# A change to a kernel

A Trainium2 kernel in Tile for eight cores. Each change is traced through the code before it is run; then its result is given, and at the end why.

## The inputs

From the reference program:

~~~python
kernel_name = 'mk_early_fusion_d1_tok_img768_r4_190628'
~~~

The reference program's inputs, by name, type and shape, before any split over the cores:

~~~text
x: bfloat16 [16, 3, 224, 224]
txt: bfloat16 [16, 128, 192]
L0_tok_W: bfloat16 [192, 3, 16, 16]
L0_tok_b: bfloat16 [192]
L0_attn_Wq: bfloat16 [12, 192, 16]
L0_attn_bq: bfloat16 [12, 16]
L0_attn_Wk: bfloat16 [12, 192, 16]
L0_attn_bk: bfloat16 [12, 16]
L0_attn_Wv: bfloat16 [12, 192, 16]
L0_attn_bv: bfloat16 [12, 16]
L0_attn_Wo: bfloat16 [192, 192]
L0_attn_bo: bfloat16 [192]
L0_ffn_router_w: bfloat16 [8, 192]
L0_ffn_w1: bfloat16 [8, 192, 768]
L0_ffn_b1: bfloat16 [8, 768]
L0_ffn_w2: bfloat16 [8, 768, 192]
L0_ffn_b2: bfloat16 [8, 192]
~~~

## The kernel

This version passes the check below.

~~~python
from concourse import bass, mybir
from concourse.masks import make_identity
from concourse.libnrt import PhysicalAddress, get_dma_mask_from_physical, logical_to_physical_core_id
from concourse.kernels.custom_comms.operand import DstId, remote_transfer
F = mybir.dt.float32
B = mybir.dt.bfloat16
AF = mybir.ActivationFunctionType
OP = mybir.AluOpType
AX = mybir.AxisListType
NB = 2
TP = 108
NT = 3
S = 324
D = 192
H = 12
NE = 8
FF = 768
C = 128
EPS = 1e-5
SUM_LO = 1e-30
SUM_HI = 1e30
NARM = 512
PIECES = ((0, (0, 1, 2)), (1, (0,)), (1, (1, 2)))
NWARM = 11
NHEAT = 5
def input_shard_spec():
    m = ("core_a", "core_b", "hbm")
    return {"x": (m, None, None, None), "txt": (m, None, None)}
def as_ap(t):
    return t[(slice(None),) * len(t.shape)]
def drain(*gens):
    for g in gens:
        for _ in g:
            pass
def weave(main, side, lead, n=1):
    i = 0
    for _ in main:
        i += 1
        if i > lead:
            for _ in range(n):
                next(side, None)
    drain(side)
def kernel(tc, ins, outs):
    nc = tc.nc
    x, txt, out = ins["x"], ins["txt"], outs[0]
    sb = tc.sbuf_pool(name="const", bufs=1)
    wk = tc.sbuf_pool(name="work", bufs=2)
    ps = tc.psum_pool(name="ps", bufs=2)
    pd = tc.psum_pool(name="pd", bufs=2)
    pb = tc.psum_pool(name="pb", bufs=2)
    dr = tc.tile_pool(name="dr", bufs=1, space=bass.MemoryType.DRAM)
    with sb as sb, wk as wk, ps as ps, pb as pb, pd as pd, dr as dr:
        def mm():
            return ps.tile([128, 512], F, name="mm")
        def mmb():
            return ps.tile([128, 1024], B, name="mm")
        def dn():
            return pd.tile([128, 512], F, name="dn")
        def dnb():
            return pd.tile([128, 1024], B, name="dn")
        def big():
            return pb.tile([128, 2, 512], F, name="big")
        ident = sb.tile([128, 128], B, name="ident")
        iota = sb.tile([128, 128], F, name="iota")
        pid1 = sb.tile([128, 1], F, name="pid1")
        iob = sb.tile([128, 128], B, name="iob")
        tri = sb.tile([128, 128], B, name="tri")
        ones = sb.tile([128, 128], B, name="ones")
        warm = sb.tile([128, 512], B, name="warm")
        R = [sb.tile([TP, NT, NE], F, name=f"R{b}") for b in range(NB)]
        Wt = [sb.tile([TP, NT, NE], F, name=f"Wt{b}") for b in range(NB)]
        Z2 = [sb.tile([TP, NT, D], B, name=f"Z2{b}") for b in range(NB)]
        H1 = [sb.tile([TP, NT, D], F, name=f"H1{b}") for b in range(NB)]
        SM = [sb.tile([TP, 3, NT, 4], F, name=f"SM{b}") for b in range(NB)]
        flags = [sb.tile([1, 1 + NE], mybir.dt.int32, name=f"flags{b}") for b in range(NB)]
        alarm = sb.tile([1, 1], mybir.dt.int32, name="alarm")
        preload = sb.tile([1, 1], F, name="preload")
        nhalf = sb.tile([128, NT], F, name="nhalf")
        padb = sb.tile([128, 1], F, name="padb")
        xs = sb.tile([48, NB, 3136], B, name="xs")
        xr = sb.tile([128, NB, 8, S], B, name="xr")
        W = sb.tile([96, 2, 768], B, name="W")
        T = sb.tile([128, NB, NT, D], B, name="T")
        Wp = sb.tile([128, 8, D], B, name="Wp")
        def heat(n):
            for _ in range(n):
                p = mm()
                nc.tensor.matmul(p[:, :], lhsT=ones[:], rhs=warm[:], start=True, stop=True)
        def load_x(b, engs):
            for c in range(3):
                engs[c].dma_start(out=xs[16 * c:16 * c + 16, b].rearrange("p (g w) -> p g w", g=14),
                                  in_=x[b, c].rearrange("(g p) w -> p g w", p=16))
        load_x(0, [nc.sync, nc.sync, nc.scalar])
        nc.scalar.dma_start(out=W[:], in_=as_ap(ins["L0_tok_W"]).rearrange("(k e) c a b -> e k (c a b)", k=2))
        nc.gpsimd.iota(iota[:], pattern=[[1, 128]], base=1, channel_multiplier=0, allow_small_or_imprecise_dtypes=True)
        nc.gpsimd.iota(pid1[:], pattern=[[0, 1]], base=1, channel_multiplier=1, allow_small_or_imprecise_dtypes=True)
        nc.vector.memset(warm[:], 1.0)
        nc.vector.memset(ones[:], 1.0)
        nc.vector.tensor_scalar(out=ident[:], in0=iota[:], scalar1=pid1[:, 0:1], scalar2=None, op0=OP.is_equal)
        nc.vector.memset(nhalf[:], -0.5)
        nc.scalar.activation(preload[:], nhalf[0:1, 0:1], AF.Exp)
        heat(NWARM)
        nc.vector.memset(xr[32:64, 0], 0.0)
        nc.vector.memset(xr[0:112, 0, :, 196:S], 0.0)
        nc.vector.memset(Wp[32:64], 0.0)
        nc.gpsimd.memset(xr[0:112, 1, :, 196:S], 0.0)
        nc.gpsimd.memset(xr[32:64, 1, :, 0:196], 0.0)
        load_x(1, [nc.sync] * 3)
        nc.vector.tensor_copy(out=padb[:], in_=ident[:, 16:17])
        for rows, ts in ((slice(0, 65), slice(0, 3)), (slice(65, 66), slice(0, 1))):
            n, m = rows.stop - rows.start, ts.stop
            for b in range(NB):
                nc.sync.dma_start(out=T[rows, b, ts, :],
                                  in_=ins["L0_tok_b"][:].unsqueeze(0).unsqueeze(0).to_broadcast([n, m, D]))
        for b in range(NB):
            nc.sync.dma_start(out=T[65:66, b, 1:3, :].rearrange("p t d -> p (t d)"),
                              in_=txt[b, 0:2, :].rearrange("t d -> (t d)").unsqueeze(0))
        nc.sync.dma_start(out=T[66:108].rearrange("p b t d -> p b (t d)"),
                          in_=txt[:, 2:128, :].rearrange("b (p t) d -> p b (t d)", t=3))
        wq = [sb.tile([97, 2, H, 16], B, name="wc" + n) for n in "qkv"]
        for n, w in zip("qkv", wq):
            for k in range(2):
                nc.sync.dma_start(out=w[0:96, k],
                                  in_=ins["L0_attn_W" + n][:, 96 * k:96 * k + 96, :].rearrange("h d e -> d h e"))
            nc.sync.dma_start(out=w[96:97, 0], in_=ins["L0_attn_b" + n][:].unsqueeze(0))
        zT = [sb.tile([128, 2, S], B, name=f"zT{b}") for b in range(NB)]
        z2s = [sb.tile([97, 2, NE, C], B, name=f"z2s{b}") for b in range(NB)]
        vp = [sb.tile([TP, NT, H, 32], B, name=f"vp{b}") for b in range(NB)]
        outb = [sb.tile([128, len(ts) * D], B, name=f"outb{i}") for i, (_, ts) in enumerate(PIECES)]
        every = [sb.tile([128, 8, len(ts) * D], B, name=f"every{i}") for i, (_, ts) in enumerate(PIECES)]
        def outp(b, t):
            for i, (pb_, ts) in enumerate(PIECES):
                if pb_ == b and t in ts:
                    return outb[i][0:TP, D * (t - ts[0]):D * (t - ts[0]) + D]
        wp = [sb.tile([128, 2, H, 32], B, name="wp" + n) for n in "qk"]
        wo = sb.tile([128, 3, D], B, name="wo")
        for i in range(2):
            nc.gpsimd.memset(wp[i][:], 0.0)
        for b in range(NB):
            nc.gpsimd.memset(zT[b][96:128], 0.0)
            nc.gpsimd.memset(zT[b][96:97, 0, :], 1.0)
        nc.gpsimd.memset(vp[0][:], 0.0)
        nc.gpsimd.memset(wo[:], 0.0)
        nc.gpsimd.memset(vp[1][:], 0.0)
        for b in range(NB):
            nc.gpsimd.memset(z2s[b][96:97, 0], 1.0)
        for j in range(4):
            nc.sync.dma_start(
                out=wo[32 * j:32 * j + 16],
                in_=as_ap(ins["L0_attn_Wo"]).rearrange("(g j e) d -> j e g d", g=3, j=4)[j])
        nc.sync.dma_start(out=wo[16:17, 0, :], in_=ins["L0_attn_bo"][:].unsqueeze(0))
        rw = sb.tile([96, 2, NE], B, name="rw")
        for k in range(2):
            nc.sync.dma_start(out=rw[:, k], in_=ins["L0_ffn_router_w"][:, 96 * k:96 * k + 96].rearrange("e d -> d e"))
        w1 = sb.tile([97, 2, NE, FF], B, name="w1")
        w2 = sb.tile([128, NE, 6, D], B, name="w2")
        b2b = sb.tile([128, NE, D], B, name="b2b")
        for k in range(2):
            nc.sync.dma_start(out=w1[0:96, k], in_=ins["L0_ffn_w1"][:, 96 * k:96 * k + 96, :].rearrange("e d f -> d e f"))
        nc.sync.dma_start(out=w1[96:97, 0].rearrange("p e f -> p (e f)"),
                          in_=as_ap(ins["L0_ffn_b1"]).rearrange("e f -> (e f)").unsqueeze(0))
        nc.sync.dma_start(out=w2[:].rearrange("p e j d -> p e (j d)"),
                          in_=as_ap(ins["L0_ffn_w2"]).rearrange("e (p j) d -> p e (j d)", j=6))
        nc.sync.dma_start(out=b2b[:].rearrange("p e d -> p (e d)"),
                          in_=as_ap(ins["L0_ffn_b2"]).rearrange("e d -> (e d)").unsqueeze(0).to_broadcast([128, NE * D]))
        def constants2():
            nc.gpsimd.tensor_copy(out=iob[:], in_=iota[:])
            nc.vector.tensor_scalar(out=tri[:], in0=iota[:], scalar1=pid1[:, 0:1], scalar2=None, op0=OP.is_ge)
        def embed_weights():
            last = {}
            for hq in range(2):
                pt = mmb()
                for q in range(4):
                    for half in range(2):
                        for k in range(2):
                            cols = W[:, k, :].rearrange("e (c p) -> e p c", p=16)[:, 4 * hq + q + 8 * half, :]
                            nc.tensor.transpose(pt[64 * half:64 * half + 48, D * q + 96 * k:D * q + 96 * k + 96],
                                                cols, ident[0:96, 0:96])
                for half in range(2):
                    e_ = nc.scalar.copy if hq and half else nc.vector.tensor_copy
                    last[half and hq] = e_(
                        out=Wp[64 * half:64 * half + 48, 4 * hq:4 * hq + 4, :].rearrange("p q d -> p (q d)"),
                        in_=pt[64 * half:64 * half + 48, 0:4 * D])
            return last
        st_h, st_qk, st_v, st_ctx = {}, {}, {}, {}
        def repack(b, half):
            src = xs[:, b].rearrange("p (n q) -> p q n", q=16)
            for q0 in (0, 4):
                if half:
                    nc.scalar.copy(out=xr[64:112, b, q0:q0 + 4, 0:196], in_=src[:, 8 + q0:12 + q0, :])
                else:
                    nc.vector.tensor_copy(out=xr[0:48, b, q0:q0 + 4, 0:196], in_=src[:, q0:q0 + 4, :])
        def embed(b):
            h = sb.tile([TP, NT, D], F, name=f"h{b}")
            st_h[b] = h
            for t in range(NT):
                p = mm()
                for q in range(8):
                    nc.tensor.matmul(p[0:TP, 0:D], lhsT=xr[0:112, b, q].rearrange("p (n t) -> p t n", t=3)[:, t, :],
                                     rhs=Wp[0:112, q, :], start=(q == 0), stop=(q == 7))
                nc.vector.tensor_tensor(out=h[:, t, :], in0=p[0:TP, 0:D], in1=T[0:TP, b, t, :], op=OP.add)
                yield
        def lnorm(h, zT, z=None):
            st = wk.tile([TP, NT, 6], F, name="st")
            mv = wk.tile([TP, NT, 2], F, name="mv")
            for t in range(NT):
                nc.vector.bn_stats(out=st[:, t, :], in_=h[:, t, :])
                nc.vector.bn_aggr(out=mv[:, t, :], in_=st[:, t, :])
            yield
            rs = wk.tile([TP, NT], F, name="rs")
            nc.gpsimd.tensor_scalar(out=rs[:], in0=mv[:, :, 1], scalar1=EPS, scalar2=None, op0=OP.add)
            nc.gpsimd.tensor_tensor(out=rs[:], in0=rs[:], in1=nhalf[0:TP], op=OP.pow)
            yield
            yield
            if z is None:
                z = wk.tile([TP, NT, D], B, name="z")
            for t in range(NT):
                nc.vector.tensor_scalar(out=z[:, t, :], in0=h[:, t, :], scalar1=mv[:, t, 0:1], scalar2=rs[:, t:t + 1],
                                        op0=OP.subtract, op1=OP.mult)
            yield
            yield
            pt = mmb()
            for t in range(NT):
                for k in range(2):
                    nc.tensor.transpose(pt[0:96, S * k + TP * t:S * k + TP * t + TP], z[:, t, 96 * k:96 * k + 96],
                                        ident[0:TP, 0:TP])
            nc.vector.tensor_copy(out=zT[0:96].rearrange("p k s -> p (k s)"), in_=pt[0:96, 0:2 * S])
            yield
        def qkv(b):
            qk = wk.tile([128, 3, 2, S], B, name="qk")
            v = wk.tile([TP, NT, H, 16], F, name="v")
            st_qk[b], st_v[b] = qk, v
            z = zT[b]
            for g in range(3):
                for i in range(2):
                    p = mm()
                    for k in range(2):
                        nc.tensor.matmul(p[:, 0:S], lhsT=wp[i][:, k, 4 * g:4 * g + 4, :].rearrange("p h e -> p (h e)"),
                                         rhs=z[:, k, :], start=(k == 0), stop=(k == 1))
                    e_ = nc.scalar.copy if i == 1 and b == 0 else nc.vector.tensor_copy
                    e_(out=qk[:, g, i], in_=p[:, 0:S])
                yield
            for t in range(NT):
                p = mm()
                for k in range(2):
                    kk = 97 if k == 0 else 96
                    nc.tensor.matmul(p[0:TP, 0:D], lhsT=z[0:kk, k, TP * t:TP * t + TP],
                                     rhs=wq[2][0:kk, k].rearrange("p h e -> p (h e)"), start=(k == 0), stop=(k == 1))
                e_ = nc.vector.tensor_copy if b else nc.scalar.copy
                e_(out=v[:, t].rearrange("p h e -> p (h e)"), in_=p[0:TP, 0:D])
                yield
        def prologue(b):
            yield from lnorm(st_h[b], zT[b])
            yield from qkv(b)
        def attention(b, safe=False):
            qk, v = st_qk[b], st_v[b]
            ctxT = st_ctx[b] = wk.tile([128, 3, S], B, name="ctxT")
            Es, rcs = {}, {}
            def finish(g):
                rc = wk.tile([TP, NT, 4], F, name="rc")
                nc.vector.reciprocal(out=rc[:], in_=rcs[g])
                nc.gpsimd.tensor_tensor(out=vp[b][:, :, 4 * g:4 * g + 4, 0:16], in0=v[:, :, 4 * g:4 * g + 4, :],
                                        in1=rc[:].unsqueeze(3).to_broadcast([TP, NT, 4, 16]), op=OP.mult)
            cps = {}
            def ctx(g, t):
                if t == 0:
                    cps[g] = dn()
                p = cps[g]
                for j in range(4):
                    nc.tensor.matmul(p[32 * j:32 * j + 32, 0:S], lhsT=vp[b][:, t, 4 * g + j, :], rhs=Es[g][:, t, j, :],
                                     start=(t == 0), stop=(t == NT - 1))
                if t < NT - 1:
                    return
                if g == 0:
                    nc.vector.tensor_scalar(out=ctxT[:, g, :], in0=p[:, 0:S], scalar1=padb[:, 0:1], scalar2=None, op0=OP.add)
                else:
                    nc.vector.tensor_copy(out=ctxT[:, g, :], in_=p[:, 0:S])
            for g in range(3):
                E = Es[g] = wk.tile([TP, NT, 4, S], B, name="E")
                sm = rcs[g] = SM[b][:, g]
                for t in range(NT):
                    tiles = []
                    for pr in range(2):
                        p = big()
                        tiles.append(p)
                        for i in range(2):
                            j = 2 * pr + i
                            nc.tensor.matmul(p[0:TP, i, 0:S], lhsT=qk[32 * j:32 * j + 32, g, 1, TP * t:TP * t + TP],
                                             rhs=qk[32 * j:32 * j + 32, g, 0, :], start=True, stop=True)
                    for pr in range(2):
                        p = tiles[pr]
                        if pr:
                            yield
                        if safe:
                            for i in range(2):
                                j = 2 * pr + i
                                nm = wk.tile([TP, 1], F, name="nm")
                                nc.vector.tensor_reduce(out=nm[:], in_=p[0:TP, i, 0:S], axis=AX.X, op=OP.max)
                                nc.vector.tensor_scalar(out=nm[:], in0=nm[:], scalar1=-0.25, scalar2=None, op0=OP.mult)
                                nc.scalar.activation(E[:, t, j, :], p[0:TP, i, 0:S], AF.Exp, bias=nm[:, 0:1], scale=0.25,
                                                     accum_out=sm[:, t, j:j + 1])
                        elif t == 0:
                            for i in range(2):
                                j = 2 * pr + i
                                nc.scalar.activation(E[:, t, j, :], p[0:TP, i, 0:S], AF.Exp, scale=0.25,
                                                     accum_out=sm[:, t, j:j + 1])
                        else:
                            nc.scalar.activation(E[:, t, 2 * pr:2 * pr + 2, :], p[0:TP, :, 0:S], AF.Exp, scale=0.25)
                            for i in range(2):
                                j = 2 * pr + i
                                scr = wk.tile([128, S], B, name="scr")
                                nc.vector.tensor_scalar(out=scr[0:TP], in0=E[:, t, j, :], scalar1=1.0, scalar2=None, op0=OP.mult,
                                                        op1=OP.add, accum_out=sm[:, t, j:j + 1])
                    if g > 0:
                        ctx(g - 1, t)
                    yield
                finish(g)
            for t in range(NT):
                ctx(2, t)
            yield
        st_G, st_mask = {}, {}
        rwD = [dr.tile([2 * NE, S], B, name=f"rwD{b}") for b in range(NB)]
        rwB = [sb.tile([128, 2 * NE, S], B, name="rwB"), xr[:].rearrange("p b q s -> p (b q) s")]
        def pack(b):
            rw_ = wk.tile([TP, NT, 2 * NE], B, name="rw_")
            nc.vector.tensor_copy(out=rw_[:, :, 0:NE], in_=R[b][:])
            nc.vector.tensor_copy(out=rw_[:, :, NE:], in_=Wt[b][:])
            pt = mmb()
            for t in range(NT):
                nc.tensor.transpose(pt[0:2 * NE, TP * t:TP * t + TP], rw_[:, t, :], ident[0:TP, 0:TP])
            rwT = wk.tile([2 * NE, S], B, name="rwT")
            nc.vector.tensor_copy(out=rwT[:], in_=pt[0:2 * NE, 0:S])
            nc.sync.dma_start(out=rwD[b][:], in_=rwT[:])
        def expand(b):
            nc.sync.dma_start(out=rwB[b][:, :, :].rearrange("p e s -> p (e s)"),
                              in_=rwD[b][:].rearrange("e s -> (e s)").unsqueeze(0).to_broadcast([128, 2 * NE * S]))
        def front(b):
            h, ctxT = st_h[b], st_ctx[b]
            h1, z2, r, w = H1[b], Z2[b], R[b], Wt[b]
            for t in range(NT):
                p = mm()
                for g in range(3):
                    nc.tensor.matmul(p[0:TP, 0:D], lhsT=ctxT[:, g, TP * t:TP * t + TP], rhs=wo[:, g, :],
                                     start=(g == 0), stop=(g == 2))
                nc.vector.tensor_tensor(out=h1[:, t, :], in0=p[0:TP, 0:D], in1=h[:, t, :], op=OP.add)
                yield
            z2T = wk.tile([96, 2, S], B, name="z2T")
            yield from lnorm(h1, z2T, z2)
            yield
            p = mm()
            for t in range(NT):
                for k in range(2):
                    nc.tensor.matmul(p[0:TP, NE * t:NE * t + NE], lhsT=z2T[0:96, k, TP * t:TP * t + TP], rhs=rw[:, k, :],
                                     start=(k == 0), stop=(k == 1))
            lg = wk.tile([TP, NT, NE], F, name="lg")
            nc.vector.tensor_copy(out=lg[:].rearrange("p t e -> p (t e)"), in_=p[0:TP, 0:NT * NE])
            top = wk.tile([TP, NT, 8], F, name="top")
            for t in range(NT):
                nc.vector.max(out=top[:, t, :], in_=lg[:, t, :])
            mask = wk.tile([TP, NT, NE], B, name="mask")
            nc.vector.tensor_tensor(out=mask[:], in0=lg[:], in1=top[:, :, 1:2].to_broadcast([TP, NT, NE]), op=OP.is_ge)
            yield
            yield
            st_mask[b] = mask
            pr_ = mm()
            flat = mask[:].rearrange("p t e -> p (t e)")
            nc.tensor.matmul(pr_[0:TP, 0:24], lhsT=tri[0:TP, 0:TP], rhs=flat, start=True, stop=False)
            nc.tensor.matmul(pr_[0:TP, 8:24], lhsT=ones[0:TP, 0:TP],
                             rhs=mask[:, 0:1, :].to_broadcast([TP, 2, NE]), start=False, stop=False)
            nc.tensor.matmul(pr_[0:TP, 16:24], lhsT=ones[0:TP, 0:TP], rhs=mask[:, 1, :], start=False, stop=True)
            ms = wk.tile([TP, NT], F, name="ms")
            nc.vector.tensor_tensor(out=ms[:], in0=top[:, :, 0], in1=top[:, :, 1], op=OP.add)
            df = wk.tile([TP, NT, NE], F, name="df")
            nc.vector.scalar_tensor_tensor(out=df[:], in0=lg[:], scalar=2.0, in1=ms[:].unsqueeze(2).to_broadcast([TP, NT, NE]),
                                           op0=OP.mult, op1=OP.subtract)
            nc.scalar.activation(df[:], df[:], AF.Tanh, scale=0.5)
            nc.vector.tensor_tensor(out=r[:].rearrange("p t e -> p (t e)"), in0=pr_[0:TP, 0:24], in1=flat, op=OP.mult)
            nc.gpsimd.tensor_scalar(out=w[:], in0=df[:], scalar1=0.5, scalar2=0.5, op0=OP.mult, op1=OP.add)
            pack(b)
            expand(b)
            yield
            G = sb.tile([TP, NT, NE, C], B, name="G")
            st_G[b] = G
            for eg in range(2):
                for e in range(4 * eg, 4 * eg + 4):
                    for t in range(NT):
                        e_ = nc.gpsimd if t == 2 and e % 4 else nc.vector
                        e_.tensor_scalar(out=G[:, t, e, :], in0=iob[0:TP, 0:C], scalar1=r[:, t, e:e + 1], scalar2=None,
                                         op0=OP.is_equal)
            yield
            yield
            yield
            for eg in range(2):
                for k in range(2):
                    p = mm()
                    for t in range(NT):
                        nc.tensor.matmul(p[0:96, 0:4 * C], lhsT=z2[:, t, 96 * k:96 * k + 96],
                                         rhs=G[:, t, 4 * eg:4 * eg + 4, :].rearrange("p e c -> p (e c)"),
                                         start=(t == 0), stop=(t == NT - 1))
                    e_ = nc.vector.tensor_copy if k else nc.scalar.copy
                    e_(out=z2s[b][0:96, k, 4 * eg:4 * eg + 4, :].rearrange("p e c -> p (e c)"), in_=p[0:96, 0:4 * C])
                    yield
        def check(bs):
            fl = wk.tile([1, NB, 1 + NE], F, name="fl")
            for b in bs:
                ok = wk.tile([TP, 36], F, name="ok")
                good = wk.tile([TP, 1], F, name="good")
                goodb = wk.tile([TP, 1], B, name="goodb")
                flat = SM[b][:].rearrange("p g t j -> p (g t j)")
                nc.vector.tensor_scalar(out=ok[:], in0=flat, scalar1=SUM_LO, scalar2=None, op0=OP.is_ge)
                nc.vector.scalar_tensor_tensor(out=ok[:], in0=flat, scalar=SUM_HI, in1=ok[:], op0=OP.is_le, op1=OP.mult,
                                               accum_out=good[:])
                nc.vector.tensor_copy(out=goodb[:], in_=good[:])
                p = mm()
                nc.tensor.matmul(p[0:1, 0:1], lhsT=ones[0:TP, 0:1], rhs=goodb[:], start=True, stop=True)
                for t in range(NT):
                    nc.tensor.matmul(p[0:1, 2:2 + NE], lhsT=ones[0:TP, 0:1], rhs=st_mask[b][:, t, :],
                                     start=(t == 0), stop=(t == NT - 1))
                nc.vector.tensor_scalar(out=fl[:, b, 0:1], in0=p[0:1, 0:1], scalar1=-1.0, scalar2=36.0 * TP,
                                        op0=OP.mult, op1=OP.add)
                nc.vector.tensor_copy(out=fl[:, b, 1:], in_=p[0:1, 2:2 + NE])
                nc.vector.tensor_copy(out=flags[b][:], in_=fl[:, b, :])
            if len(bs) < NB:
                return
            most = wk.tile([1, NB, 1], F, name="most")
            nc.vector.tensor_reduce(out=most[:], in_=fl[:, :, 1:], axis=AX.X, op=OP.max)
            nc.vector.tensor_scalar(out=most[:], in0=most[:], scalar1=float(C), scalar2=0.0, op0=OP.subtract, op1=OP.max)
            nc.vector.tensor_tensor(out=most[:], in0=most[:], in1=fl[:, :, 0:1], op=OP.add)
            nc.vector.tensor_tensor(out=alarm[:], in0=most[:, 0], in1=most[:, 1], op=OP.add)
        def window(b, e, wi):
            z2w = wk.tile([97, 2, C], B, name="z2w")
            nc.gpsimd.memset(z2w[96:97, 0], 1.0)
            r2 = wk.tile([TP, NT], F, name="r2")
            nc.vector.tensor_scalar(out=r2[:], in0=R[b][:, :, e], scalar1=float(-C * wi), scalar2=None, op0=OP.add)
            G2 = wk.tile([TP, NT, C], B, name="G2")
            for t in range(NT):
                nc.vector.tensor_scalar(out=G2[:, t, :], in0=iob[0:TP, 0:C], scalar1=r2[:, t:t + 1], scalar2=None, op0=OP.is_equal)
            for k in range(2):
                p = mm()
                for t in range(NT):
                    nc.tensor.matmul(p[0:96, 0:C], lhsT=Z2[b][:, t, 96 * k:96 * k + 96], rhs=G2[:, t, :],
                                     start=(t == 0), stop=(t == NT - 1))
                nc.vector.tensor_copy(out=z2w[0:96, k, :], in_=p[0:96, 0:C])
            for t in range(NT):
                nc.vector.tensor_scalar(out=G2[:, t, :], in0=G2[:, t, :], scalar1=Wt[b][:, t, e:e + 1], scalar2=None, op0=OP.mult)
            pf = big()[:].rearrange("p a c -> p (a c)")
            for j in range(6):
                for k in range(2):
                    kk = 97 if k == 0 else 96
                    nc.tensor.matmul(pf[:, C * j:C * j + C], lhsT=w1[0:kk, k, e, :].rearrange("p (f j) -> p j f", j=6)[:, j, :],
                                     rhs=z2w[0:kk, k, :], start=(k == 0), stop=(k == 1))
            hT = wk.tile([128, 6, C], B, name="hT")
            nc.scalar.activation(hT[:].rearrange("p j c -> p (j c)"), pf[:, 0:6 * C], AF.Gelu)
            p = dn()
            for j in range(6):
                nc.tensor.matmul(p[0:C, 0:D], lhsT=hT[:, j, :], rhs=w2[:, e, j, :], start=(j == 0), stop=(j == 5))
            y = wk.tile([C, D], B, name="y2")
            nc.vector.tensor_tensor(out=y[:], in0=p[0:C, 0:D], in1=b2b[0:C, e, :], op=OP.add)
            pt = dnb()
            for t in range(NT):
                nc.tensor.transpose(pt[0:C, TP * t:TP * t + TP], G2[:, t, :], ident[0:TP, 0:TP])
            GT2 = wk.tile([128, S], B, name="scr")
            nc.vector.tensor_copy(out=GT2[0:C], in_=pt[0:C, 0:S])
            for t in range(NT):
                p = dn()
                nc.tensor.matmul(p[0:TP, 0:D], lhsT=GT2[0:C, TP * t:TP * t + TP], rhs=y[:], start=True, stop=True)
                o = H1[b][:, t, :] if b else outp(b, t)
                nc.vector.tensor_tensor(out=o, in0=p[0:TP, 0:D], in1=o, op=OP.add)
        def repair():
            for b in range(NB):
                bad = nc.values_load(flags[b][0:1, 0:1], min_val=0, max_val=36 * TP)
                with tc.If(bad > 0):
                    drain(attention(b, safe=True), front(b))
                    check([b])
                    if b == 0:
                        drain(experts(0))
                for e in range(NE):
                    n = nc.values_load(flags[b][0:1, 1 + e:2 + e], min_val=0, max_val=S)
                    with tc.If(n > C):
                        window(b, e, 1)
                        with tc.If(n > 2 * C):
                            window(b, e, 2)
        def experts(b):
            GT = sb.tile([C, NE, S], B, name="GT")
            ys = wk.tile([C, NE, D], B, name="ys")
            hTs = {}
            def up(e):
                p = big()
                pf = p[:].rearrange("p a c -> p (a c)")
                for j in range(6):
                    for k in range(2):
                        kk = 97 if k == 0 else 96
                        nc.tensor.matmul(pf[:, C * j:C * j + C],
                                         lhsT=w1[0:kk, k, e, :].rearrange("p (f j) -> p j f", j=6)[:, j, :],
                                         rhs=z2s[b][0:kk, k, e, :], start=(k == 0), stop=(k == 1))
                hT = wk.tile([128, 6, C], B, name="hT")
                hTs[e] = hT
                nc.scalar.activation(hT[:].rearrange("p j c -> p (j c)"), pf[:, 0:6 * C], AF.Gelu)
            def down(e):
                p = dn()
                for j in range(6):
                    nc.tensor.matmul(p[0:C, 0:D], lhsT=hTs[e][:, j, :], rhs=w2[:, e, j, :], start=(j == 0), stop=(j == 5))
                nc.vector.tensor_tensor(out=ys[:, e, :], in0=p[0:C, 0:D], in1=b2b[0:C, e, :], op=OP.add)
            def place(ep):
                e, w = slice(2 * ep, 2 * ep + 2), slice(NE + 2 * ep, NE + 2 * ep + 2)
                if ep:
                    nc.vector.scalar_tensor_tensor(out=GT[:, e, :], in0=rwB[b][0:C, e, :], scalar=pid1[0:C, 0:1],
                                                   in1=rwB[b][0:C, w, :], op0=OP.is_equal, op1=OP.mult)
                else:
                    nc.gpsimd.tensor_scalar(out=GT[:, e, :], in0=rwB[b][0:C, e, :], scalar1=pid1[0:C, 0:1], scalar2=None,
                                            op0=OP.is_equal)
                    nc.gpsimd.tensor_tensor(out=GT[:, e, :], in0=GT[:, e, :], in1=rwB[b][0:C, w, :], op=OP.mult)
            up(0)
            yield
            for e in range(NE):
                if e + 1 < NE:
                    up(e + 1)
                down(e)
                if 2 < e < 7:
                    place(e - 3)
                yield
            for t in range(NT):
                p = dn()
                for e in range(NE):
                    nc.tensor.matmul(p[0:TP, 0:D], lhsT=GT[:, e, TP * t:TP * t + TP], rhs=ys[:, e, :],
                                     start=(e == 0), stop=(e == NE - 1))
                nc.vector.tensor_tensor(out=outp(b, t), in0=p[0:TP, 0:D], in1=H1[b][:, t, :], op=OP.add)
                yield
        with tc.block(schedule_with_timeline_sim=True):
            with tc.high_priority():
                repack(0, 0)
                repack(0, 1)
            last = embed_weights()
            heat(NHEAT)
            for i, n in enumerate("qk"):
                nc.gpsimd.tensor_copy(out=wp[i][0:97, 0, :, 0:16], in_=wq[i][:, 0])
                nc.gpsimd.tensor_copy(out=wp[i][0:96, 1, :, 0:16], in_=wq[i][0:96, 1])
            drain(embed(0))
            first = prologue(0)
            for _ in range(3):
                next(first)
            for half in range(2):
                with tc.issue_after(last[half].ins):
                    repack(1, half)
            drain(embed(1))
            drain(first)
            constants2()
            weave(attention(0), prologue(1), 0, 2)
            weave(attention(1), front(0), 0, 2)
            drain(front(1))
            check(range(NB))
            drain(experts(0))
        pid = nc.sync.partition_id()
        alarmed = nc.values_load(alarm[0:1, 0:1], min_val=0, max_val=NB * (36 * TP + S))
        with tc.collective(replica_groups=[list(range(8))], shared_outs=[ev[:] for ev in every], sems=len(PIECES)) as cc:
            def send(i):
                for arm in tc.SwitchCoreId([mybir.EngineType.Pool], n=NARM):
                    rank = arm.logical % 8
                    base = arm.logical - rank
                    node = arm.node_id_4 & 1
                    phys = [logical_to_physical_core_id(base + r, node, trn_type="TRN2") for r in range(8)]
                    masks = [get_dma_mask_from_physical(ph, phys[0]) for ph in phys]
                    if rank:
                        pa = PhysicalAddress.from_phys(phys[0])
                        cc.remote_dma_fused([remote_transfer(
                            dst_ids=[DstId(rid=pa.rid, pnc=pa.pnc)], dma_engine_mask=masks[rank],
                            remote_sem=cc.sems[i].sem, src=outb[i][0:TP, :], dst=every[i][0:TP, rank, :])])
                    else:
                        if i == 0:
                            cc.wait_entry_barrier(synchronizes=[ev[:] for ev in every])
                        nc.gpsimd.tensor_copy(out=every[i][0:TP, 0, :], in_=outb[i][0:TP, :])
                        cc.wait_inc(cc.sems[i], sum(bin(m).count("1") for m in masks[1:]), acquire=[every[i][:]])
            with tc.If(alarmed < 1) as fast:
                send(0)
                ex = experts(1)
                with tc.block(schedule_with_timeline_sim=True):
                    for _ in range(NE + 2):
                        next(ex)
                send(1)
                with tc.block(schedule_with_timeline_sim=True):
                    drain(ex)
                send(2)
            with fast.Else():
                repair()
                send(0)
                drain(experts(1))
                send(1)
                send(2)
        with tc.If(pid < 1):
            for i, (b, ts) in enumerate(PIECES):
                for k in range(2):
                    nc.sync.dma_start(
                        out=out[b:16:2][4 * k:4 * k + 4].rearrange("r (p t) d -> p r t d", t=3)[:, :, ts[0]:ts[-1] + 1, :],
                        in_=every[i][0:TP, 4 * k:4 * k + 4, :].rearrange("p r (t d) -> p r t d", d=D))
~~~

## The check

Each version is built for the chip and then run in the instruction-level simulator with its race detector on. The run must end, and the outputs must be finite and agree with the reference within bounds. A version can fail by a data race, a semaphore race, a deadlock, NaN or inf, wrong values, a read of memory that it has not written, or a refusal by the build. The simulator fills memory that was never written with NaN and refuses most reads of bytes that still belong to an earlier tile. Tile gives a tile its slot at its first write; tiles of one tag take their slots in the order in which the code first writes them, while other ready work may be reordered; a deadlock over slots is found when the kernel is built.

## Change 1, to the kernel above

~~~diff
--- before.py
+++ after.py
@@ -74,6 +74,9 @@
         SM = [sb.tile([TP, 3, NT, 4], F, name=f"SM{b}") for b in range(NB)]
         flags = [sb.tile([1, 1 + NE], mybir.dt.int32, name=f"flags{b}") for b in range(NB)]
         alarm = sb.tile([1, 1], mybir.dt.int32, name="alarm")
+        M = [sb.tile([TP, NT, NE], B, name=f"M{b}") for b in range(NB)]
+        alarm_ = sb.tile([1, NB], F, name="alarm_")
+        minus_c = sb.tile([1, 1], F, name="minus_c")
         preload = sb.tile([1, 1], F, name="preload")
         nhalf = sb.tile([128, NT], F, name="nhalf")
         padb = sb.tile([128, 1], F, name="padb")
@@ -98,6 +101,7 @@
         nc.vector.memset(ones[:], 1.0)
         nc.vector.tensor_scalar(out=ident[:], in0=iota[:], scalar1=pid1[:, 0:1], scalar2=None, op0=OP.is_equal)
         nc.vector.memset(nhalf[:], -0.5)
+        nc.vector.memset(minus_c[:], -float(C))
         nc.scalar.activation(preload[:], nhalf[0:1, 0:1], AF.Exp)
         heat(NWARM)
         nc.vector.memset(xr[32:64, 0], 0.0)
@@ -318,7 +322,7 @@
             for t in range(NT):
                 ctx(2, t)
             yield
-        st_G, st_mask = {}, {}
+        st_G = {}
         rwD = [dr.tile([2 * NE, S], B, name=f"rwD{b}") for b in range(NB)]
         rwB = [sb.tile([128, 2 * NE, S], B, name="rwB"), xr[:].rearrange("p b q s -> p (b q) s")]
         def pack(b):
@@ -334,7 +338,7 @@
         def expand(b):
             nc.sync.dma_start(out=rwB[b][:, :, :].rearrange("p e s -> p (e s)"),
                               in_=rwD[b][:].rearrange("e s -> (e s)").unsqueeze(0).to_broadcast([128, 2 * NE * S]))
-        def front(b):
+        def front(b, safe=False):
             h, ctxT = st_h[b], st_ctx[b]
             h1, z2, r, w = H1[b], Z2[b], R[b], Wt[b]
             for t in range(NT):
@@ -357,11 +361,10 @@
             top = wk.tile([TP, NT, 8], F, name="top")
             for t in range(NT):
                 nc.vector.max(out=top[:, t, :], in_=lg[:, t, :])
-            mask = wk.tile([TP, NT, NE], B, name="mask")
+            mask = M[b]
             nc.vector.tensor_tensor(out=mask[:], in0=lg[:], in1=top[:, :, 1:2].to_broadcast([TP, NT, NE]), op=OP.is_ge)
             yield
             yield
-            st_mask[b] = mask
             pr_ = mm()
             flat = mask[:].rearrange("p t e -> p (t e)")
             nc.tensor.matmul(pr_[0:TP, 0:24], lhsT=tri[0:TP, 0:TP], rhs=flat, start=True, stop=False)
@@ -378,6 +381,8 @@
             nc.gpsimd.tensor_scalar(out=w[:], in0=df[:], scalar1=0.5, scalar2=0.5, op0=OP.mult, op1=OP.add)
             pack(b)
             expand(b)
+            if not safe:
+                watch(b)
             yield
             G = sb.tile([TP, NT, NE, C], B, name="G")
             st_G[b] = G
@@ -400,33 +405,38 @@
                     e_ = nc.vector.tensor_copy if k else nc.scalar.copy
                     e_(out=z2s[b][0:96, k, 4 * eg:4 * eg + 4, :].rearrange("p e c -> p (e c)"), in_=p[0:96, 0:4 * C])
                     yield
-        def check(bs):
-            fl = wk.tile([1, NB, 1 + NE], F, name="fl")
-            for b in bs:
-                ok = wk.tile([TP, 36], F, name="ok")
-                good = wk.tile([TP, 1], F, name="good")
-                goodb = wk.tile([TP, 1], B, name="goodb")
-                flat = SM[b][:].rearrange("p g t j -> p (g t j)")
-                nc.vector.tensor_scalar(out=ok[:], in0=flat, scalar1=SUM_LO, scalar2=None, op0=OP.is_ge)
-                nc.vector.scalar_tensor_tensor(out=ok[:], in0=flat, scalar=SUM_HI, in1=ok[:], op0=OP.is_le, op1=OP.mult,
-                                               accum_out=good[:])
-                nc.vector.tensor_copy(out=goodb[:], in_=good[:])
-                p = mm()
-                nc.tensor.matmul(p[0:1, 0:1], lhsT=ones[0:TP, 0:1], rhs=goodb[:], start=True, stop=True)
-                for t in range(NT):
-                    nc.tensor.matmul(p[0:1, 2:2 + NE], lhsT=ones[0:TP, 0:1], rhs=st_mask[b][:, t, :],
-                                     start=(t == 0), stop=(t == NT - 1))
-                nc.vector.tensor_scalar(out=fl[:, b, 0:1], in0=p[0:1, 0:1], scalar1=-1.0, scalar2=36.0 * TP,
-                                        op0=OP.mult, op1=OP.add)
-                nc.vector.tensor_copy(out=fl[:, b, 1:], in_=p[0:1, 2:2 + NE])
-                nc.vector.tensor_copy(out=flags[b][:], in_=fl[:, b, :])
-            if len(bs) < NB:
-                return
-            most = wk.tile([1, NB, 1], F, name="most")
-            nc.vector.tensor_reduce(out=most[:], in_=fl[:, :, 1:], axis=AX.X, op=OP.max)
-            nc.vector.tensor_scalar(out=most[:], in0=most[:], scalar1=float(C), scalar2=0.0, op0=OP.subtract, op1=OP.max)
-            nc.vector.tensor_tensor(out=most[:], in0=most[:], in1=fl[:, :, 0:1], op=OP.add)
-            nc.vector.tensor_tensor(out=alarm[:], in0=most[:, 0], in1=most[:, 1], op=OP.add)
+        def usable(b):
+            flat = SM[b][:].rearrange("p g t j -> p (g t j)")
+            ok = wk.tile([TP, 36], F, name="ok")
+            okh = wk.tile([TP, 36], B, name="okh")
+            nc.gpsimd.tensor_scalar(out=ok[:], in0=flat, scalar1=SUM_LO, scalar2=None, op0=OP.is_ge)
+            nc.gpsimd.tensor_scalar(out=okh[:], in0=flat, scalar1=SUM_HI, scalar2=None, op0=OP.is_le)
+            nc.gpsimd.tensor_tensor(out=okh[:], in0=okh[:], in1=ok[:], op=OP.mult)
+            return okh
+        def watch(b):
+            bad = wk.tile([TP, 36], B, name="bad")
+            nc.gpsimd.tensor_scalar(out=bad[:], in0=usable(b)[:], scalar1=-2.0 * C, scalar2=2.0 * C, op0=OP.mult, op1=OP.add)
+            p = mm()
+            nc.tensor.matmul(p[0:1, 0:36], lhsT=ones[0:TP, 0:1], rhs=bad[:], start=True, stop=True)
+            for t in range(NT):
+                nc.tensor.matmul(p[0:1, 36:36 + NE], lhsT=ones[0:TP, 0:1], rhs=M[b][:, t, :],
+                                 start=(t == 0), stop=(t == NT - 1))
+            over = wk.tile([1, 36 + NE], F, name="over")
+            nc.scalar.activation(over[:], p[0:1, 0:36 + NE], AF.Relu, bias=minus_c[0:1, :], accum_out=alarm_[:, b:b + 1])
+            if b:
+                nc.vector.tensor_tensor(out=alarm[:], in0=alarm_[:, 0:1], in1=alarm_[:, 1:2], op=OP.add)
+        def check(b):
+            okh = usable(b)
+            p = mm()
+            nc.tensor.matmul(p[0:1, 0:36], lhsT=ones[0:TP, 0:1], rhs=okh[:], start=True, stop=True)
+            for t in range(NT):
+                nc.tensor.matmul(p[0:1, 36:36 + NE], lhsT=ones[0:TP, 0:1], rhs=M[b][:, t, :],
+                                 start=(t == 0), stop=(t == NT - 1))
+            fl = wk.tile([1, 1 + NE], F, name="fl")
+            nc.vector.tensor_reduce(out=fl[:, 0:1], in_=p[0:1, 0:36], axis=AX.X, op=OP.add)
+            nc.vector.tensor_scalar(out=fl[:, 0:1], in0=fl[:, 0:1], scalar1=-1.0, scalar2=36.0 * TP, op0=OP.mult, op1=OP.add)
+            nc.vector.tensor_copy(out=fl[:, 1:], in_=p[0:1, 36:36 + NE])
+            nc.vector.tensor_copy(out=flags[b][:], in_=fl[:])
         def window(b, e, wi):
             z2w = wk.tile([97, 2, C], B, name="z2w")
             nc.gpsimd.memset(z2w[96:97, 0], 1.0)
@@ -468,10 +478,11 @@
                 nc.vector.tensor_tensor(out=o, in0=p[0:TP, 0:D], in1=o, op=OP.add)
         def repair():
             for b in range(NB):
+                check(b)
                 bad = nc.values_load(flags[b][0:1, 0:1], min_val=0, max_val=36 * TP)
                 with tc.If(bad > 0):
-                    drain(attention(b, safe=True), front(b))
-                    check([b])
+                    drain(attention(b, safe=True), front(b, safe=True))
+                    check(b)
                     if b == 0:
                         drain(experts(0))
                 for e in range(NE):
@@ -548,10 +559,9 @@
             weave(attention(0), prologue(1), 0, 2)
             weave(attention(1), front(0), 0, 2)
             drain(front(1))
-            check(range(NB))
             drain(experts(0))
         pid = nc.sync.partition_id()
-        alarmed = nc.values_load(alarm[0:1, 0:1], min_val=0, max_val=NB * (36 * TP + S))
+        alarmed = nc.values_load(alarm[0:1, 0:1], min_val=0, max_val=1 << 24)
         with tc.collective(replica_groups=[list(range(8))], shared_outs=[ev[:] for ev in every], sems=len(PIECES)) as cc:
             def send(i):
                 for arm in tc.SwitchCoreId([mybir.EngineType.Pool], n=NARM):
~~~

### Trace

1. Hunks in order.
 - New const tiles: `M[b]` [108,3,8] bf16, `alarm_` [1,2] fp32, `minus_c` [1,1] fp32.
 - `minus_c` gets a VectorE memset to -128.
 - `st_mask` goes.
 - `front` gains `safe`, and its mask now lives in `M[b]` instead of the work tag "mask".
 - After `expand(b)`, `watch(b)` is called unless `safe`.
 - The old `check(bs)` becomes `usable` (GpSimd; tags "ok", "okh"), `watch` (tags "bad", "over", PSUM tag "mm") and `check(b)` (tag "fl", PSUM tag "mm").
 - `repair` calls `check(b)` before loading flags and calls `front(b, safe=True)`.
 - The block no longer calls `check(range(NB))`; the alarm's `max_val` becomes `1 << 24`.

2. Writers before readers. `alarm_[:, 0:1]` is written by `accum_out` in `watch(0)`, inside `weave(attention(1), front(0), 0, 2)`. Column 1 is written by `watch(1)` in `drain(front(1))`. The add `in0=alarm_[:, 0:1], in1=alarm_[:, 1:2]` sits under `if b:`, after both. `alarm` is thus written before `values_load(alarm...)`. `minus_c` is set before any activation uses it. `M[b]` is written by the `is_ge` in `front(b)`, whole [108,3,8], before `watch(b)`. Tile orders these through its access history. Nothing is read unwritten here.

3. Are `flags` still written before they are read? The only reads are in `repair`, and `check(b)` is now the first statement of its loop, ahead of `nc.values_load(flags[b][0:1, 0:1]...)`. It writes all nine columns: `fl[:, 0:1]` by the reduce, `fl[:, 1:]` by the copy of 8. After a bad attention, `check(b)` runs again inside the If, before the window counts are loaded. The fast arm reads no flags.

4. Is SM[b] complete when `watch(b)` reads it? `attention(0)` is the main generator of the weave that precedes the one running `front(0)`, so all 36 columns of SM[0] have been written in program order. `front(1)` is drained after the weave of `attention(1)`. The GpSimd reads therefore depend on earlier writes. In repair, `attention(b, safe=True)` rewrites SM[b] after the first `check(b)` has read it, an ordinary tracked write after read.

5. PSUM in `watch`. The first matmul writes p[0:1, 0:36] with start and stop; three then write p[0:1, 36:44], start at t=0 and stop at t=2. The second start clears written bits over the whole bank and quadrant, columns 0 to 35 included. Does that lose the first result? The Trainium skill's PSUM page says that such a matmul clears bits, not data, and no later matmul accumulates on 0:36. The read covers 0:44, all written. The row is 44 fp32 = 176 bytes, one bank.

6. Arithmetic. `usable` gives 1 where the sum lies in range, else 0; a NaN sum fails both comparisons and gives 0. `bad` is -256·ok+256, so 0 or 256, exact in bf16. A column sum is 0, or at least 256. Relu(x-128) gives 0 for 0 and at least 128 for one bad entry. The expert counts give max(0, count-128), the same threshold as `n > C`. Healthy inputs give alarm 0, so `alarmed < 1` holds. The maximum is about 2·(36·(27648-128)+8·196), near 1.98 million, below 1<<24. In `check`, column sums are at most 108 and the total at most 3888, which gives the old flag 3888 minus the good count.

7. Engines. `usable` touches SBUF only, so GpSimd's lack of a PSUM port does not matter. The Relu reads PSUM on ScalarE and writes SBUF, with a bias of one value for one partition, the form the safe attention uses. The skill's ScalarE page lists relu as present in every table set, so no missing table arises. `tensor_reduce` reads PSUM once and writes fp32. The mixed input `okh` bf16 with `ok` fp32 is elementwise, with each result 0 or 1. No instruction has two PSUM inputs.

8. Slots of tag "mm", two banks. First writes run pr_, pack's pt, watch's p, then the gather tiles. pr_ is freed by the product into `r`; pt by the copy to `rwT`; p by the Relu. The matmul into p waits for `bad`, which waits for SM[b] and the GpSimd queue. The GpSimd work ahead is the vp scaling of `finish` and the `w` scaling. `finish` needs E sums, which use the tags "big" and "scr" and no later "mm". `w` needs `df`, computed before. Could a later mm tile be needed for `bad`? No: nothing feeding SM[b] comes from `front(b)`. No cycle. `okh`, `bad`, `over` each have two slots, two main-path tiles, and accesses that finish without a later tile.

9. Space, in bytes per partition with 32-byte padding. Const before: 10464 (small tiles, R, Wt, Z2, H1, SM, flags), 31360 (xs 12544, xr 10368, W 3072, T 2304, Wp 3072), 42720 (wq to rw, `every` 18432 among them), 46080 (w1, w2, b2b), 4608 (h0, h1), 10368 (rwB), 6144 (G), 5184 (GT): 156928. New const: 128+32+32 = 192, giving 157120. Work, one slot: 26784 without the check tags; minus mask 64; plus ok 160, okh 96, bad 96, over 192, fl 64: 27328, doubled 54656. The total is 211776 against about 212,800, leaving about 1,000. The old total is 211200, so growth is 576. Tight, but inside the usable figure that the skill's SBUF page gives.

10. Removed block. The old `check` stood before `experts(0)`; its waits were for data and for slots of its tags. The alarm's read after the block now depends on the add in `watch(1)`. The collective's sends, semaphores and barriers are unchanged, so no count on `cc.sems` moves.

11. Weighing. No fault followed from a step. The riskiest new access is the ScalarE read of p[0:1, 0:44] after a second start in its bank; it closes because the two groups cover 0:36 and 36:44 and neither accumulates over the other. The remaining doubt is the about 1,000 bytes of space and the builder's acceptance of the GpSimd comparisons. A pass is forecast.

Verdict before the run: it passes the check (chance of passing: 85 in 100).

### Result

The version passed the check.

## Why change 1 passed

A near version deadlocked:

~~~text
concourse.bass_interp.DeadlockException: Deadlock detected!
Tile mask_3719 (needed by I-3414, BassTileConditionalBlock from kernel.py::483) is waiting for a slot of tag 'mask' (without tag= or offset=, a tile's tag is its name) of pool 'work' (bufs=2); all of that tag's slots are held by mask_1042, mask_771.
If the tiles on a line above must be live at the same time, raise bufs= for their tag or give some of them another tag.
Core 0, ins I-4025, InstTensorLoad from kernel.py::489 deadlocked waiting for instruction I-3802, InstTensorCopy from kernel.py::439 to complete in instruction I-4025
[cut]
~~~

From that version to this one:

~~~diff
--- before.py
+++ after.py
@@ -75,4 +75,5 @@
         flags = [sb.tile([1, 1 + NE], mybir.dt.int32, name=f"flags{b}") for b in range(NB)]
         alarm = sb.tile([1, 1], mybir.dt.int32, name="alarm")
+        M = [sb.tile([TP, NT, NE], B, name=f"M{b}") for b in range(NB)]
         alarm_ = sb.tile([1, NB], F, name="alarm_")
         minus_c = sb.tile([1, 1], F, name="minus_c")
@@ -322,5 +323,5 @@
                 ctx(2, t)
             yield
-        st_G, st_mask = {}, {}
+        st_G = {}
         rwD = [dr.tile([2 * NE, S], B, name=f"rwD{b}") for b in range(NB)]
         rwB = [sb.tile([128, 2 * NE, S], B, name="rwB"), xr[:].rearrange("p b q s -> p (b q) s")]
@@ -361,9 +362,8 @@
             for t in range(NT):
                 nc.vector.max(out=top[:, t, :], in_=lg[:, t, :])
-            mask = wk.tile([TP, NT, NE], B, name="mask")
+            mask = M[b]
             nc.vector.tensor_tensor(out=mask[:], in0=lg[:], in1=top[:, :, 1:2].to_broadcast([TP, NT, NE]), op=OP.is_ge)
             yield
             yield
-            st_mask[b] = mask
             pr_ = mm()
             flat = mask[:].rearrange("p t e -> p (t e)")
@@ -420,5 +420,5 @@
             nc.tensor.matmul(p[0:1, 0:36], lhsT=ones[0:TP, 0:1], rhs=bad[:], start=True, stop=True)
             for t in range(NT):
-                nc.tensor.matmul(p[0:1, 36:36 + NE], lhsT=ones[0:TP, 0:1], rhs=st_mask[b][:, t, :],
+                nc.tensor.matmul(p[0:1, 36:36 + NE], lhsT=ones[0:TP, 0:1], rhs=M[b][:, t, :],
                                  start=(t == 0), stop=(t == NT - 1))
             over = wk.tile([1, 36 + NE], F, name="over")
@@ -431,5 +431,5 @@
             nc.tensor.matmul(p[0:1, 0:36], lhsT=ones[0:TP, 0:1], rhs=okh[:], start=True, stop=True)
             for t in range(NT):
-                nc.tensor.matmul(p[0:1, 36:36 + NE], lhsT=ones[0:TP, 0:1], rhs=st_mask[b][:, t, :],
+                nc.tensor.matmul(p[0:1, 36:36 + NE], lhsT=ones[0:TP, 0:1], rhs=M[b][:, t, :],
                                  start=(t == 0), stop=(t == NT - 1))
             fl = wk.tile([1, 1 + NE], F, name="fl")
~~~

The easiest place to break is the new reach of the top-2 mask. `repair` now opens with `check(b)`, whose matmuls read `rhs=M[b][:, t, :]`, so masks written in the main block are read again in the alarm arm, where `front(b, safe=True)` may write a replacement.

The near version kept `mask = wk.tile([TP, NT, NE], B, name="mask")`: two slots, held by mask_771 and mask_1042 (likely batches 0 and 1). The conditional block from `repair` needed a third, mask_3719. For batch 0 that write comes before `check(1)`, which still reads batch 1's mask, so that slot cannot be free. The message says both slots were held; why mask_771 was not yet released is not printed. The waiting load likely stands behind the flags copy in a `check`.

Here `mask = M[b]` uses const tiles, one name per batch. The safe `front` rewrites `M[b]` in place, ordered after `check(b)`'s reads, and asks for no further slot for the mask. The deciding rule, that a tile waits for a slot of its tag, is in the message.

The earlier kernel also had two "mask" slots, but `check(range(NB))` read both main masks inside the block, and `repair` read only the one it had just written.

On a chip. No chip run of this version is shown, and a pass in the simulator leaves that open.

The trace in hindsight. The forecast was right, but the trace did not test the main risk. Step 1 records that the mask moves to `M[b]`; step 2 closes only write before read. Step 8 counts slots of "mm" and of `okh`, `bad`, `over` on the main path and never asks why a mask read in `repair` cannot stay in a two-slot tag.

Step 8 is false where it says "The GpSimd work ahead is the vp scaling of `finish` and the `w` scaling": the `rs` add and power of `lnorm` are also ahead, and before `watch(1)` part of batch 0's `G`. None needs a later mm tile, so its close stands.

Step 9's 211776 bytes and step 6's bound recount correctly. The pass settles the space and build doubts of step 11.

To carry over. When a check moves into a later conditional arm, count, for each tag it reads, the earlier tiles it reads together with the tiles that arm writes against the slots of the tag; do this on the repair path as well as the main one.
